# A change to a kernel

A Trainium2 kernel in raw Bass. Each change is traced through the code before it is run; then its result is given, and at the end why.

## The inputs

From the reference program:

~~~python
kernel_name = 'mk_flamingo_gated_d1_seqx_r4_68bb3c'
~~~

The reference program's inputs, by name, type and shape:

~~~text
x: float32 [16, 112, 512]
ctx_512: float32 [16, 375, 128]
g_xattn: float32 [1]
g_ffn: float32 [1]
L0_xattn_Wq: float32 [2048, 512]
L0_xattn_w_kc_q: float32 [16, 128, 384]
L0_xattn_w_kc_kv: float32 [16, 128, 128]
L0_xattn_W_qr: float32 [16, 384, 64]
L0_xattn_W_kr: float32 [16, 128, 64]
L0_xattn_Wo: float32 [512, 2048]
L0_ffn_gate_w: float32 [64, 512]
L0_ffn_gu_w: float32 [64, 256, 512]
L0_ffn_dp_w: float32 [64, 512, 128]
L0_ffn_sh_gate_w: float32 [128, 512]
L0_ffn_sh_up_w: float32 [128, 512]
L0_ffn_sh_down_w: float32 [512, 128]
L0_ffn_sh_gate1_w: float32 [1, 512]
~~~

## The kernel

This version passes the check below. Parts that the changes do not touch are left out, as marked.

~~~python
from contextlib import ExitStack
import numpy as np
import concourse.bass as bass
from concourse import mybir
F32 = mybir.dt.float32
F32R = mybir.dt.float32r
I32 = mybir.dt.int32
U32 = mybir.dt.uint32
ALU = mybir.AluOpType
ACT = mybir.ActivationFunctionType
AX_X = mybir.AxisListType.X
B, S, C = 16, 112, 512
L, D = 375, 128
H, K, Q, R = 16, 128, 384, 64
E, I, TOP = 64, 128, 8
EPS = 1e-5
P = 128
CJ = C // P
QC = 3
# ... lines 20 to 23 left out
GB = 4
NG = B // GB
GT = GB * S
ROWS = H * S
RT = ROWS // P
# ... lines 29 to 73 left out
NBK = -(-RT // 4)
TB = 4
TURN_LAG, ATTEND_LAG = 4, 2
ROPE_STEPS = ("cos", "sin left", "sin right", "add", "high", "low")
# ... lines 78 to 84 stand in the diff
SCATTERS = {"scatter low": range(TOP // 2), "scatter high": range(TOP // 2, TOP),
            **{f"scatter {k}": range(k, k + 1) for k in range(TOP)}}
NR = 16
# ... lines 88 to 93 left out
NF, NO, NX, NW, NV, NP = 3, 4, 8, 2, 4, 4
V_LATE_WEIGHTS, V_LATE_TOKENS = range(NV, NV + 6), range(NV + 6, NV + 9)
V_LATE = range(NV, NV + 9)
LAST_RING = [h for h in range(H) if h not in V_LATE]
# ... lines 98 to 103 left out
def left_over(g):
    return [*range((g + 1) * GB - LEFT[g], (g + 1) * GB)]
def slots(g, i):
    at = START[LEFT[g]][i]
    whole = {"turn": at + 2, "router": at + 4, "choose": at + 5, "rank": at + 7, "place": at + 8}
    if g:
        whole.update({f"scatter {k}": at + 9 + k for k in range(TOP)})
    return {"stats": max(0, at - 2), "norm": max(1, at - 1), **(whole if i < GB - LEFT[g] else {})}
def between(g, slot):
    if g == 0:
        return []
    if g == 2 and slot in BEHIND_FILL_AT:
        n = BEHIND_FILL_AT.index(slot)
# ... lines 117 to 120 left out
def held(p):
    if p == NG:
        return [B - 3, B - 2]
    return left_over(p - 1) if p else []
# ... lines 125 to 131 stand in the diff
LATE = {HALF + 1: ("norm", FIRST_LATE), HALF + 2: ("turn", FIRST_LATE), HALF + 3: ("norm", FIRST_LATE + 1),
        HALF + 4: ("router", FIRST_LATE), HALF + 5: ("choose", FIRST_LATE), HALF + 6: ("norm", FIRST_LATE + 2),
        HALF + 7: ("rank", FIRST_LATE), HALF + 8: ("place", FIRST_LATE), HALF + 9: ("scatter low", FIRST_LATE),
        HALF + 11: ("scatter high", FIRST_LATE)}
LAST = B - 1
END = [(step, LAST) for step in ("keep", "stats", "norm", "turn", "router", "choose", "rank", "place", "order",
# ... lines 138 to 140 left out
def rope_done(m):
    return ROPES * (m // QC) + (2, 4, 7)[m % QC]
def scaled_by(n):
    g, t = n // (GB * RT), n % (GB * RT) + 2
    if g == NG - 1 and HALF <= t:
        if n % 2 and t - HALF in POOL_FREE:
# ... lines 147 to 150 left out
for _n in range(B * RT):
    SCALED[_n] = scaled_by(_n), sum(scaled_by(m) == scaled_by(_n) for m in range(_n + 1))
def route_banks(b):
    if b == LAST:
# ... lines 155 to 163 stand in the diff
    return min(TB * blk + TB - 1, RT - 1)
def attend_at(t):
    i = t - TURN_LAG - ATTEND_LAG
# ... lines 167 to 169 left out
    return (b, tile // TB) if tile % TB == TB - 1 or tile == RT - 1 else None
# ... lines 171 to 177 left out
def rows_put(x):
    return sum(TILES[y][1] for y in range(x % NY, x + 1, NY))
def build(nc, a, out):
    with ExitStack() as ctx:
        def kept(name, shape, dt=F32):
            return ctx.enter_context(nc.sbuf_tensor(name, shape, dt))
        def sem(name):
            return ctx.enter_context(nc.semaphore(name))
        bank = [ctx.enter_context(nc.psum_tensor(f"bank{i}", [P, 512], F32)) for i in range(8)]
# ... lines 187 to 199 left out
        before = kept("before", [S, S])
# ... lines 201 to 220 left out
        tanh_g = kept("tanh_g", [P, 2])
# ... lines 222 to 228 left out
        def sb(name, shape, dt=F32):
            return att_ctx.enter_context(nc.sbuf_tensor(name, shape, dt))
        with ExitStack() as late_ctx:
            v_late = [[late_ctx.enter_context(nc.sbuf_tensor(f"v_late{h}{p}", [D, C], F32R)) for p in "hl"]
# ... lines 233 to 242 left out
        v_w = [[sb(f"v_w{i}{p}", [D, C], F32R) for p in "hl"] for i in range(2)]
# ... lines 244 to 246 left out
        with ExitStack() as late_ctx:
            v_late += [[late_ctx.enter_context(nc.sbuf_tensor(f"v_late{h}{p}", [D, C], F32R)) for p in "hl"]
# ... lines 249 to 256 left out
        row_max = sb("row_max", [P, NP])
# ... lines 258 to 273 left out
        with ExitStack() as turn_ctx:
            def turn_sb(name, shape, dt=F32):
                return turn_ctx.enter_context(nc.sbuf_tensor(name, shape, dt))
# ... lines 277 to 280 left out
        prob = [sb(f"prob{i}", [P, L]) for i in range(NP)]
        prob_t = [[sb(f"prob_t{i}{p}", [LP, LJ, TB * P], F32R) for p in "hl"] for i in range(2)]
        q_t = [sb(f"q_t{p}", [D, GB, H, S], F32R) for p in "hl"]
        def q_rows(part, b, at, width):
            return q_t[part][:, b % GB, :, :].rearrange("d h s -> d (h s)")[:, at:at + width]
        att_ctx.close()
        with ExitStack() as expert_ctx:
            def expert_sb(name, shape, dt=F32):
                return expert_ctx.enter_context(nc.sbuf_tensor(name, shape, dt))
# ... lines 290 to 331 left out
        s_v_late = sem("s_v_late")
# ... lines 333 to 338 left out
        s_vl = [sem(f"s_vl{i}") for i in range(NV)]
# ... lines 340 to 345 left out
        s_ql, s_rope, s_radd = sem("s_ql"), sem("s_rope"), sem("s_radd")
        s_qd, s_qd_hi, s_qd_lo = sem("s_qd"), sem("s_qd_hi"), sem("s_qd_lo")
        s_krope, s_kt, s_kt_hi, s_kt_lo = sem("s_krope"), sem("s_kt"), sem("s_kt_hi"), sem("s_kt_lo")
        s_score, s_max, s_exp, s_inv = sem("s_score"), sem("s_max"), sem("s_exp"), sem("s_inv")
        s_scaled = {who: sem(f"s_scaled_{who}") for who in ("act", "pool", "dve")}
# ... lines 351 to 356 stand in the diff
        s_base_st = [sem(f"s_base_st{i}") for i in range(2)]
        s_slots = [sem(f"s_slots{i}") for i in range(NROWS + 2)]
        s_blank = sem("s_blank")
# ... lines 360 to 370 left out
        lp = {n: sem(f"s_loop_{n}") for n in ("load", "found", "own", "next", "to", "rows", "turn", "turned",
                                              "gu", "tanh", "half", "inner", "down", "y", "stored")}
        s_loop_put = sem("s_loop_put_dma")
        s_sh_tr, s_sh_out, s_sh_tanh, s_sh_wt, s_sh_v, s_sh_w = s_qp, s_qd, s_hk_hi, s_qd_hi, s_hk_lo, s_qd_lo
        s_p_pair, s_p_add, s_p_sum, s_base_in = s_radd, s_xlow, s_x2, s_zero
        s_p_out, p_out_from = s_x[:NC], 16 * B // NX
        def wait_attention_over(eng):
            eng.wait_ge(s_route, NR * B)
# ... lines 379 to 397 left out
        def sync(sp):
# ... lines 399 to 434 left out
            def reload_wcq(n):
                if H <= n < NQ:
                    sp.wait_ge(s_ql, QC * (n - 1))
# ... lines 438 to 464 left out
            def store_v(h):
                sp.wait_ge(s_v_lo, h + 1)
                for p in range(2):
                    sp.dma_start(v_dram[h, p], v_w[h % 2][p][:].bitcast(F32)).then_inc(s_v_st[h % 2], 16)
            def load_v(n):
                if n < NG * H + len(LAST_RING):
                    h = n % H if n < NG * H else LAST_RING[n - NG * H]
                    if n >= NV:
                        sp.wait_ge(s_o, n - NV + 1)
# ... lines 474 to 477 left out
                    for p in range(2):
                        sp.dma_start(v_w[n % NV][p][:].bitcast(F32), v_dram[h, p]).then_inc(s_vl[n % NV], 16)
            def load_v_late():
# ... lines 481 to 485 left out
                for h in V_LATE:
                    for p in range(2):
                        sp.dma_start(v_late[h - V_LATE[0]][p][:].bitcast(F32), v_dram[h, p]).then_inc(s_v_late, 16)
# ... lines 489 to 495 left out
            def load_early():
                sp.wait_ge(s_o, NG * H)
# ... lines 498 to 504 left out
            def finish(step, b):
                if step == "norm":
                    sp.wait_ge(s_nm2, b + 1)
                    i = row_buffer(b)
                    sp.dma_start(xn2_dram[b * S:(b + 1) * S, :], rows[i][:, 0:C]).then_inc(s_xn2_st[i], 16)
                    sp.dma_start(base[b * S:(b + 1) * S, :], x_sb[b % NX][:]).then_inc(s_base_st[b // GB % 2], 16)
# ... lines 511 to 638 left out
            def load_parts(i):
                if i >= NC:
                    sp.wait_ge(s_p_pair, QC * NQ + i - NC + 1)
# ... lines 642 to 652 left out
        def tensor(pe):
            def products(out_ap, weights, moving, first, last):
                (wh, wl), (mh, ml) = weights, moving
                pe.matmul(out_ap, wh, mh, start=first, stop=False)
                pe.matmul(out_ap, wh, ml, start=False, stop=False)
                return pe.matmul(out_ap, wl, mh, start=False, stop=last)
            def turn_x(b):
                pe.wait_ge(s_nm1, b + 1)
                if b >= GB:
# ... lines 662 to 664 left out
                    if b % GB == 0 and b > GB:
                        pe.wait_ge(s_route, NR * (b - GB - LEFT[b // GB - 2]))
# ... lines 667 to 670 left out
            def turn_context(b):
# ... lines 672 to 678 left out
                elif b == B - GB + 1:
                    pe.wait_ge(s_route, NR * (B - GB - LEFT[NG - 2]))
# ... lines 681 to 685 left out
            def project(g, h):
# ... lines 687 to 691 left out
                    pe.wait_ge(s_wq_lo, n + 1)
                if h:
                    pe.wait_ge(s_hk_lo, n)
# ... lines 695 to 703 stand in the diff
                m.then_inc(s_qp, 1)
            def latent(g, h):
                n = g * H + h
# ... lines 707 to 709 left out
                    pe.wait_ge(s_wcq_hi, n + 1)
                    pe.wait_ge(s_wcq_lo, n + 1)
                pe.wait_ge(s_hk_lo, n + 1)
# ... lines 713 to 718 stand in the diff
                        pe.wait_ge(s_rope, rope_done(m - 4))
                    products(bank[1 + m % 4][0:QW, 0:GT], [w[:, c * QW:(c + 1) * QW] for w in wcq_s[n % 2]],
                             [x[:] for x in q_hk[h % 2]], True, True).then_inc(s_ql, 1)
            def fold_m(h):
# ... lines 723 to 725 left out
                for c in range(QC):
# ... lines 727 to 736 left out
            def to_context(g, h):
# ... lines 738 to 742 left out
                if h:
                    pe.wait_ge(s_qd_lo, n)
                for c in range(QC):
                    pe.wait_ge(s_radd, QC * n + c + 1)
                    m = pe.matmul(bank[5][:, 0:GT], m_w[n % NW][:, c, :], q_rope[h % 2][:, c, :],
                                  start=(c == 0), stop=(c == QC - 1))
                m.then_inc(s_qd, 1)
            def score_tile(g, b, t):
# ... lines 751 to 761 stand in the diff
                bk = 3 + n % 2
                who, value = SCALED[n]
                pe.wait_ge(s_scaled[who], value)
                if n >= 2:
                    pe.wait_ge(s_pt_lo, n - 1)
                if n == (B - GB) * RT + HALF - TURN_LAG:
                    pe.wait_ge(s_x2, B - GB + 1)
                    pe.wait_ge(s_x2t, B - GB)
                for j in range(LJ):
                    m = pe.transpose(bank[bk][0:LP, j * P:(j + 1) * P], prob[n % NP][:, j * LP:(j + 1) * LP], ident[:])
                m.then_inc(s_pt, 1)
            def attend(g, b, blk):
                n, width = b * NBK + blk, min(TB, RT - TB * blk) * P
                bk = 5 + n % 2
                pe.wait_ge(s_pt_lo, b * RT + block_end(blk) + 1)
                if blk == 0:
# ... lines 778 to 783 stand in the diff
                    pe.wait_ge(s_x2, B - 1)
                for j in range(LJ):
# ... lines 786 to 820 stand in the diff
                        pe.wait_ge(s_kt_lo, B)
                        pe.wait_ge(s_route, NR * b)
                    elif b in left_over(b // GB) or b > B - GB:
                        pe.wait_ge(s_x2t, b)
                    elif b < B - GB:
                        pe.wait_ge(s_route, NR * (b - 1) + R_RANKED)
                    for j in range(CJ):
                        m = pe.transpose(bank[turned][:, j * S:(j + 1) * S], rows[row_buffer(b)][:, j * P:(j + 1) * P],
                                         ident[0:S, 0:S])
                    m.then_inc(s_x2tr, 1)
                if step == "router":
                    pe.wait_ge(s_x2t, b + 1)
                    if 0 < b < B - GB and b not in left_over(b // GB):
                        pe.wait_ge(s_route, NR * (b - 1) + R_MASK)
                    if b in left_over(NG - 2):
                        pe.wait_ge(s_kt_lo, B)
                    for j in range(CJ):
                        m = pe.matmul(bank[logits][0:S, 0:E], xn2_t[:, j, :], token_w[:, j, 0:E],
# ... lines 839 to 844 stand in the diff
                if step == "order":
                    pe.wait_ge(s_route, NR * b + R_COUNT)
                    pe.matmul(bank[6][0:E, 0:P], count[:], ones[:], start=True, stop=True)
                    pe.matmul(bank[6][0:E, P:P + E], ones[:, 0:E], count[:], start=True, stop=True).then_inc(s_total, 1)
                    pe.wait_ge(s_ranked, 5)
                    pe.matmul(bank[7][:, 0:E], number[:], at_place[:], start=True, stop=True)
                    pe.matmul(bank[7][:, E:2 * E], total[:], at_place[:], start=True, stop=True).then_inc(s_total, 1)
# ... lines 852 to 854 left out
            for g in range(NG):
                for h in range(H + 2):
# ... lines 857 to 860 left out
                    if 1 <= h <= H:
                        latent(g, h - 1)
                    if g == 0 and h == CONTEXT_AT:
# ... lines 864 to 869 stand in the diff
                        fold_v(h - FOLD_AT)
                    for step, b in between(g, 2 * h + 1):
                        finish(step, b)
# ... lines 873 to 882 stand in the diff
                        turn_tile(g * GB + (t - TURN_LAG) // RT, (t - TURN_LAG) % RT)
# ... lines 884 to 896 stand in the diff
                size, tiles = TILES[x]
                pe.wait_ge(s_xg[x % NXE], 16 * (x // NXE + 1))
                for t in range(tiles):
# ... lines 900 to 906 left out
            def inner(x):
# ... lines 908 to 910 left out
                for bk, at in ((3, 0), (4, I)):
                    if x:
                        pe.wait_ge(s_inner, 4 * (x - 1) + (1 if bk == 3 else 2))
                    for j in range(CJ):
                        m = products(bank[bk][:, 0:cap], [w[:, j, at:at + I] for w in w_gu_s[x % 2]],
# ... lines 916 to 933 left out
            def body(eng, r, x):
# ... lines 935 to 937 left out
                m.then_inc(lp["turn"], 1)
# ... lines 939 to 983 left out
        def vector(dve):
# ... lines 985 to 1003 left out
            def turn_context(b):
                high, low = kv_t[b % 2]
                dve.wait_ge(s_kt_hi, b + 1)
                dve.tensor_tensor(low[:, 0:L], bank[7][:, 0:L], high[:, 0:L], ALU.subtract).then_inc(s_kt_lo, 1)
# ... lines 1008 to 1019 left out
            def latent(n):
                rope, half = q_rope[n % 2], QW // 2
                for c in range(QC):
# ... lines 1023 to 1029 left out
                    if n >= 1:
                        dve.wait_ge(s_radd, QC * (n - 1) + other + 1)
                    src = bank[1 + m % 4][:, 0:GT].rearrange("p (b s) -> p b s", b=GB)
                    dve.tensor_tensor(rope[:, c, :].rearrange("p (b s) -> p b s", b=GB), src,
                                      cos_q[:, c, :].unsqueeze(1).to_broadcast([QW, GB, S]), ALU.mult).then_inc(s_rope, 1)
                    for at, to, size in ((0, 0, QW),) if c < 2 else ((0, half, half), (half, 0, half)):
                        table = sin_q[at:at + size, other, :].unsqueeze(1).to_broadcast([size, GB, S])
                        dve.tensor_tensor(q_sin[to:to + size, other, :].rearrange("p (b s) -> p b s", b=GB),
                                          src[at:at + size], table, ALU.mult).then_inc(s_rope, 1)
            def to_context(n):
                h = n % H
                dve.wait_ge(s_qd_hi, n + 1)
                dve.tensor_tensor(q_t[1][:, :, h, :], bank[5][:, 0:GT].rearrange("p (b s) -> p b s", b=GB),
                                  q_t[0][:, :, h, :], ALU.subtract).then_inc(s_qd_lo, 1)
            def score_tile(n):
                i = n % NP
# ... lines 1046 to 1052 stand in the diff
                if n >= NP:
                    who, value = SCALED[n - NP]
                    dve.wait_ge(s_scaled[who], value)
                dve.reciprocal(row_inv[:, i:i + 1], row_sum[:, i:i + 1]).then_inc(s_inv, 1)
            def normalise(n):
                i = n % NP
                if SCALED[n][0] == "dve":
                    dve.wait_ge(s_inv, n + 1)
                    dve.tensor_scalar(prob[i][:], prob[i][:], row_inv[:, i:i + 1], None, ALU.mult)\
                       .then_inc(s_scaled["dve"], 1)
            def split_low(b, t):
                n = b * RT + t
                high, low = (p[:, :, (t % TB) * P:(t % TB + 1) * P] for p in prob_t[(b * NBK + t // TB) % 2])
                dve.wait_ge(s_pt_hi, n + 1)
                dve.tensor_tensor(low, bank[3 + n % 2][0:LP, 0:LJ * P].rearrange("p (j r) -> p j r", j=LJ), high,
                                  ALU.subtract).then_inc(s_pt_lo, 1)
            def keep_context(b, blk):
                n, width = b * NBK + blk, min(TB, RT - TB * blk) * P
                dve.wait_ge(s_ctx_hi, n + 1)
                dve.tensor_tensor(q_rows(1, b, blk * TB * P, width), bank[5 + n % 2][:, 0:width],
                                  q_rows(0, b, blk * TB * P, width), ALU.subtract).then_inc(s_ctx_lo, 1)
            def stats_x2(b):
                st = ln_stats[b % GB]
                dve.wait_ge(s_x2, b + 1)
                if b >= GB:
                    dve.wait_ge(s_nm2, b - GB + 1)
                dve.bn_stats(st[:, 0:6], x_sb[b % NX][:]).then_inc(s_bn2, 1)
# ... lines 1080 to 1086 stand in the diff
                    if p == NG - 1:
# ... lines 1088 to 1096 stand in the diff
                row = rows[row_buffer(b)]
                dve.wait_ge(s_token, b + 1)
                if b:
                    dve.wait_ge(s_route, at)
                dve.max(top[:], lg).then_inc(s_route, 1)
                dve.wait_ge(s_route, at + R_TOP)
                dve.max_index(top_i[:], top[:], lg).then_inc(s_route, 1)
                dve.match_replace(out=left[:], in_to_replace=top[:], in_values=lg, imm_value=-3.4028235e38)\
                   .then_inc(s_route, 1)
                dve.wait_ge(s_route, at + R_LEFT)
                dve.tensor_tensor(mask[:], left[:], lg, ALU.not_equal).then_inc(s_route, 1)
                dve.tensor_copy(row[:, ID_AT:W_AT].rearrange("s (a k) -> s a k", a=2),
                                top_i[:].unsqueeze(1).to_broadcast([S, 2, TOP])).then_inc(s_route, 1)
                dve.tensor_scalar(small[:, 0:1], top[:, 0:1], -1.0, None, ALU.mult).then_inc(s_route, 1)
                dve.wait_ge(s_route, at + R_CHOSEN)
                each = [S, TOP, E]
                dve.tensor_tensor(scratch_e[:], expert[:].unsqueeze(1).to_broadcast(each),
                                  row[:, ID_AT:ID_AT + TOP].unsqueeze(2).to_broadcast(each), ALU.is_equal).then_inc(s_route, 1)
                dve.wait_ge(s_weigh, b + 1)
                dve.reciprocal(small[:, 2:3], small[:, 1:2]).then_inc(s_route, 1)
                dve.wait_ge(s_route, at + R_EACH + 1)
                dve.tensor_tensor(small[:, 3:4], small[:, 2:3], tanh_g[0:S, 1:2], ALU.mult).then_inc(s_route, 1)
                dve.wait_ge(s_route, at + R_EACH + 2)
                dve.tensor_scalar(row[:, W_AT:TO_AT], raised[:], small[:, 3:4], None, ALU.mult).then_inc(s_route, 1)
                dve.tensor_scalar(row[:, TO_AT:RW], own_row[:], float(b * S * KY), None, ALU.add).then_inc(s_route, 1)
            def put_in_place(b):
                at, ranks = NR * b, bank[route_banks(b)[2]][0:S, 0:E]
                dve.wait_ge(s_rank, b + 1)
                dve.tensor_tensor(rank_sb[:], ranks, expert_entries[:], ALU.add).then_inc(s_route, 1)
                dve.wait_ge(s_route, at + R_RANKED)
                dve.tensor_tensor(scratch_e[:], scratch_e[:], rank_sb[:].unsqueeze(1).to_broadcast([S, TOP, E]), ALU.mult)\
                   .then_inc(s_route, 1)
                dve.wait_ge(s_route, at + R_RANKED + 1)
                dve.tensor_reduce(place[:], scratch_e[:], AX_X, ALU.add).then_inc(s_route, 1)
                dve.wait_ge(s_route, at + R_RANKED + 2)
                dve.tensor_copy(pos_i[row_buffer(b)][:], place[:]).then_inc(s_route, 1)
                dve.tensor_tensor(count[:], count[:], mask[:], ALU.add).then_inc(s_route, 1)
            def finish(step, b):
                if step == "keep":
                    keep_x2(b)
                if step == "stats":
                    stats_x2(b)
                if step == "norm":
                    st = ln_stats[b % GB]
                    i, earlier = row_buffer(b), row_before(b)
                    if earlier is not None:
                        dve.wait_ge(s_x2tr, earlier + 1)
                        dve.wait_ge(s_xn2_st[i], 16 * row_uses(earlier))
                        dve.wait_ge(s_slots[i], 16 * TOP * row_uses(earlier))
                    dve.wait_ge(s_rs2, 2 * (b + 1))
                    dve.tensor_scalar(rows[i][:, 0:C], x_sb[b % NX][:], st[:, 6:7], st[:, 0:1], ALU.subtract, ALU.mult)\
                       .then_inc(s_nm2, 1)
                if step == "choose":
                    choose(b)
                if step == "place":
                    put_in_place(b)
                if step == "order":
                    dve.wait_ge(s_total, 1)
                    dve.tensor_copy(total[:], bank[6][0:E, 0:P]).then_inc(s_ranked, 1)
                    dve.tensor_tensor(key_own[:], bank[6][0:E, 0:1], lower_own[:], ALU.add).then_inc(s_ranked, 1)
                    dve.tensor_tensor(key[:], bank[6][0:E, P:P + E], lower_first[:], ALU.add).then_inc(s_ranked, 1)
                    dve.wait_ge(s_ranked, 3)
                    dve.tensor_scalar(left[0:E, :], key[:], key_own[:], 0.0, ALU.is_gt, ALU.add, accum_out=place_of[:])\
                       .then_inc(s_ranked, 1)
                    dve.wait_ge(s_ranked, 4)
                    dve.tensor_scalar(at_place[:], expert[0:E, :], place_of[:], None, ALU.is_equal).then_inc(s_ranked, 1)
                    dve.wait_ge(s_total, 2)
                    dve.tensor_copy(order[:], bank[7][0:1, 0:E]).then_inc(s_order, 1)
                    dve.tensor_copy(order_f[:], bank[7][:, 0:E]).then_inc(s_order, 1)
            dve.wait_ge(s_first, 32)
            for part in (*kv_t[0], *kv_t[1]):
                dve.tensor_scalar(part[:, L:L + 1], ident[:, 0:1], 0.0, None, ALU.mult).then_inc(s_pad, 1)
# ... lines 1169 to 1177 left out
            for g in range(NG):
                for h in range(H + 2):
# ... lines 1180 to 1185 left out
                    if 1 <= h <= H:
                        latent(g * H + h - 1)
                    if g == 0 and h == CONTEXT_AT:
# ... lines 1189 to 1194 stand in the diff
                        finish(step, b)
                if g == 0:
                    fold_v(H - 1)
                    dve.wait_ge(s_late, LATE_LOADED)
                for t in range(GB * RT + ALL_LAGS):
# ... lines 1200 to 1206 stand in the diff
                            choose(b)
                            put_in_place(b)
                        project_out(NG - 1)
                    if g == NG - 1 and LATE.get(t):
                        finish(*LATE.get(t))
                    if attend_at(t - 1):
                        b, blk = attend_at(t - 1)
                        keep_context(g * GB + b, blk)
                    if 0 <= t - 2 < GB * RT:
                        normalise(n - 2)
                    if 0 <= t - TURN_LAG < GB * RT:
                        split_low(g * GB + (t - TURN_LAG) // RT, (t - TURN_LAG) % RT)
# ... lines 1219 to 1237 left out
            dve.tensor_scalar(excess[:], excess[:], (TR - 1) / 2, 1.0 / TR, ALU.add, ALU.mult).then_inc(s_rounds, 1)
            dve.wait_ge(s_rounds, 2)
            dve.tensor_reduce(most[:, 0:1], excess[:], AX_X, ALU.max).then_inc(s_rounds, 1)
            dve.wait_ge(s_rounds, 3)
            dve.tensor_scalar(most[:, 1:2], most[:, 0:1], ROUND, -ROUND, ALU.add, ALU.add).then_inc(s_rounds, 1)
# ... lines 1243 to 1246 left out
            def turn(x):
# ... lines 1248 to 1261 left out
            def inner(x):
# ... lines 1263 to 1270 left out
                dve.scalar_tensor_tensor(both, half, 0.5, bank[4][:, 0:cap], ALU.mult, ALU.mult).then_inc(s_inner, 1)
# ... lines 1272 to 1277 left out
            def find_own(x):
# ... lines 1279 to 1287 left out
                dve.scalar_tensor_tensor(found[0:size, 0:n, :], row[:, :, ID_AT:W_AT], order_f[0:size, x:x + 1],
                                         row[:, :, W_AT:RW], ALU.is_equal, ALU.mult).then_inc(s_own, 1)
# ... lines 1290 to 1300 left out
            dve.tensor_scalar(l_room, bank[7][0:1, E:2 * E], float(-TR), 0.0, ALU.add, ALU.max).then_inc(s_rounds, 1)
            dve.tensor_scalar(l_first, bank[7][0:1, 0:E], float(SPAN), None, ALU.mult).then_inc(s_rounds, 1)
# ... lines 1303 to 1305 left out
            dve.tensor_tensor(starts[:], l_at, l_first, ALU.add).then_inc(s_rounds, 1)
# ... lines 1307 to 1313 left out
            def body(eng, r, x):
                row, at_x = x_g[0][0:TR, 0, :], bass.ds(x, 1)
                take(eng, "load", 32)
                eng.scalar_tensor_tensor(found[0:TR, 0, :], row[:, ID_AT:W_AT], order_f[0:TR, at_x], row[:, W_AT:RW],
                                         ALU.is_equal, ALU.mult).then_inc(lp["found"], 1)
# ... lines 1319 to 1326 left out
                eng.tensor_tensor(starts[:, at_x], l_at[:, at_x], l_first[:, at_x], ALU.add).then_inc(lp["to"], 1)
# ... lines 1328 to 1330 left out
                eng.scalar_tensor_tensor(e_half[0][:, 0:TR], e_tanh[0][:, 0:TR], 1.0, bank[2][:, 0:TR], ALU.add,
                                         ALU.mult).then_inc(lp["half"], 1)
                take(eng, "half")
                eng.scalar_tensor_tensor(e_inner[0][:, 0:TR], e_half[0][:, 0:TR], 0.5, bank[3][:, 0:TR], ALU.mult,
                                         ALU.mult).then_inc(lp["inner"], 1)
            behind_loop(dve, body)
            def shared_product(i):
# ... lines 1338 to 1342 left out
                dve.scalar_tensor_tensor(sh_v[i % 2][:], sh_t[i % 2][:], 1.0, gate, ALU.add, ALU.mult).then_inc(s_sh_v, 1)
# ... lines 1344 to 1348 left out
            def add_six(i):
                k = p_in[i % NC]
                dve.wait_ge(s_p_in[i % NC], 16 * (i // NC + 1))
                dve.tensor_tensor(k[:, 0:4, :], k[:, 0:4, :], k[:, 4:8, :], ALU.add).then_inc(s_p_add, 1)
                dve.wait_ge(s_p_add, B + 2 * i + 1)
                dve.tensor_tensor(k[:, 0:2, :], k[:, 0:2, :], k[:, 2:4, :], ALU.add).then_inc(s_p_add, 1)
            def add_base(i):
                o = p_sum[i % NC]
                dve.wait_ge(s_p_pair, QC * NQ + i + 1)
                dve.wait_ge(s_sh_out, NQ + i + 1)
                dve.tensor_tensor(o[:], o[:], bank[5 + i % 3][:], ALU.add).then_inc(s_p_sum, 1)
            AHEAD = 2
            dve.tensor_scalar(tanh_quarter[:], tanh_g[:, 1:2], 0.25, None, ALU.mult).then_inc(s_pad, 1)
# ... lines 1362 to 1369 left out
        def scalar(act):
# ... lines 1371 to 1376 left out
            def high_context(b):
                act.wait_ge(s_krope, 6 * b + 4)
                if b >= 2:
                    act.wait_ge(s_ctx, NBK * (b - 1))
                act.activation(kv_r[b % 2][0][:], kv_full[:], ACT.Copy).then_inc(s_krope, 1)
            def turn_context(b):
# ... lines 1383 to 1385 left out
                act.activation(kv_t[b % 2][0][:, 0:L], bank[7][:, 0:L], ACT.Copy).then_inc(s_kt_hi, 1)
# ... lines 1387 to 1393 left out
            def split_wcq(n):
                if n < H:
                    act.wait_ge(s_wcq_ld[n % NW], 16 * (n // NW + 1))
                    if n >= 2:
                        act.wait_ge(s_ql, QC * (n - 1))
                        act.wait_ge(s_wcq_st[n % 2], 32 * (n // 2))
                    act.activation(wcq_s[n % 2][0][:], wcq[n % NW][:], ACT.Copy).then_inc(s_wcq_hi, 1)
            def project(n):
                act.wait_ge(s_qp, n + 1)
                if n >= 2:
                    act.wait_ge(s_ql, QC * (n - 1))
                act.activation(q_hk[n % 2][0][:], bank[0][:, 0:GT], ACT.Copy).then_inc(s_hk_hi, 1)
            def to_context(n):
                g, h = divmod(n, H)
                act.wait_ge(s_qd, n + 1)
                if h == 0 and g:
                    act.wait_ge(s_o, g * H)
                act.activation(q_t[0][:, :, h, :], bank[5][:, 0:GT].rearrange("p (b s) -> p b s", b=GB), ACT.Copy)\
                   .then_inc(s_qd_hi, 1)
            def fold_m(h):
# ... lines 1414 to 1417 left out
                act.activation(m_w[h % NW][:], bank[6][0:QW, 0:QC * D].rearrange("p (c d) -> p c d", d=D), ACT.Copy)\
                   .then_inc(s_m_copy, 1)
            def exponentials(n):
                i = n % NP
                act.wait_ge(s_max, n + 1)
# ... lines 1423 to 1429 stand in the diff
                if SCALED[n][0] == "act":
                    act.wait_ge(s_inv, n + 1)
                    act.activation(prob[i][:], prob[i][:], ACT.Copy, scale=row_inv[:, i:i + 1])\
                       .then_inc(s_scaled["act"], 1)
            def split_high(b, t):
                n, blk = b * RT + t, b * NBK + t // TB
                act.wait_ge(s_pt, n + 1)
                if blk >= 2:
                    act.wait_ge(s_ctx, blk - 1)
                act.activation(prob_t[blk % 2][0][:, :, (t % TB) * P:(t % TB + 1) * P],
                               bank[3 + n % 2][0:LP, 0:LJ * P].rearrange("p (j r) -> p j r", j=LJ), ACT.Copy)\
                   .then_inc(s_pt_hi, 1)
            def keep_context(b, blk):
                n, width = b * NBK + blk, min(TB, RT - TB * blk) * P
                act.wait_ge(s_ctx, n + 1)
                act.activation(q_rows(0, b, blk * TB * P, width), bank[5 + n % 2][:, 0:width], ACT.Copy)\
                   .then_inc(s_ctx_hi, 1)
            def fold_v(h):
# ... lines 1448 to 1450 left out
                act.activation(v_w[h % 2][0][:], bank[7][:], ACT.Copy).then_inc(s_v_hi, 1)
            def finish(step, b):
                if step == "turn":
                    act.wait_ge(s_x2tr, b + 1)
                    if b:
                        act.wait_ge(s_token, b)
                    act.activation(xn2_t[:], bank[route_banks(b)[0]][:, 0:CJ * S].rearrange("p (j s) -> p j s", j=CJ),
                                   ACT.Copy).then_inc(s_x2t, 1)
                if step == "choose":
                    act.wait_ge(s_route, NR * b + R_SHIFT)
                    act.activation(raised[:], top[:], ACT.Exp, bias=small[:, 0:1], accum_out=small[:, 1:2])\
                       .then_inc(s_weigh, 1)
# ... lines 1463 to 1465 left out
            for g in range(NG):
                for h in range(H + 2):
# ... lines 1468 to 1473 left out
                    if g == 0 and h == CONTEXT_AT - 1:
                        high_context(0)
                    if g == 0 and h == CONTEXT_AT:
# ... lines 1477 to 1482 stand in the diff
                        fold_v(h - FOLD_AT)
                    for step, b in between(g, 2 * h + 1):
                        finish(step, b)
                if g == 0:
                    act.wait_ge(s_late, LATE_LOADED)
                    act.activation(tanh_g[:], gates[:], ACT.Tanh).then_inc(s_tanh, 1)
                for t in range(GB * RT + ALL_LAGS):
                    n = g * GB * RT + t
                    if g == NG - 1 and t == HALF:
                        for b in held(NG - 1):
                            finish("turn", b)
                            finish("choose", b)
                    if g == NG - 1 and LATE.get(t):
                        finish(*LATE.get(t))
                    if attend_at(t - 1):
                        b, blk = attend_at(t - 1)
# ... lines 1499 to 1505 stand in the diff
                    if t < GB * RT:
                        b, i = g * GB + t // RT, t % RT
                        if i == 7 and b + GB < B:
                            turn_x(b + GB)
                        if ROPE_AT.get(i) == "high" and b + 1 < B:
# ... lines 1511 to 1513 left out
                for b in held(g if g < NG - 1 else NG):
                    finish("turn", b)
                    finish("choose", b)
            for step, b in END:
                finish(step, b)
            act.wait_ge(s_route, NR * B)
            def turn(x):
# ... lines 1521 to 1596 left out
        def gpsimd(pool):
            def spread(st, s_bn, s_rs, b):
                pool.wait_ge(s_bn, 2 * (b + 1))
                pool.tensor_scalar(st[:, 0:1], st[:, 7:8], EPS, None, ALU.add).then_inc(s_rs, 1)
# ... lines 1601 to 1607 left out
            def rope_context(b, step):
                hd = D // 2
                if step == "cos":
# ... lines 1611 to 1616 left out
                    pool.tensor_tensor(kv_full[:], kv_raw[:], cos_k[:], ALU.mult).then_inc(s_krope, 1)
                if step == "sin left":
                    pool.tensor_tensor(kv_tmp[:, :, 0:hd], kv_raw[:, :, hd:D], sin_k[:, :, 0:hd], ALU.mult).then_inc(s_krope, 1)
                if step == "sin right":
                    pool.tensor_tensor(kv_tmp[:, :, hd:D], kv_raw[:, :, 0:hd], sin_k[:, :, hd:D], ALU.mult).then_inc(s_krope, 1)
                if step == "add":
                    pool.wait_ge(s_krope, 6 * b + 3)
                    pool.tensor_tensor(kv_full[:], kv_full[:], kv_tmp[:], ALU.add).then_inc(s_krope, 1)
# ... lines 1625 to 1628 left out
            def latent(n):
                o = q_rope[n % 2]
                for c in range(QC):
                    pool.wait_ge(s_rope, ROPES * n + (4, 4, 7)[c])
                    pool.tensor_tensor(o[:, c, :], o[:, c, :], q_sin[:, c, :], ALU.add).then_inc(s_radd, 1)
# ... lines 1634 to 1639 left out
            def project_out(p):
                if p == NG - 1:
                    for b in PASSES[p]:
                        spread(ln_stats[b % GB], s_bn2, s_rs2, b)
            def finish(step, b):
                if step == "stats":
                    spread(ln_stats[b % GB], s_bn2, s_rs2, b)
                for k in SCATTERS.get(step, ()):
                    i = row_buffer(b)
                    if k % (TOP // 2) == 0:
                        pool.wait_ge(s_route, NR * b + R_POS)
                        pool.wait_ge(s_zero, 16 * E)
                    pool.indirect_dma_start(slot_rows, bass.IndirectOffsetOnAxis(ap=pos_i[i][:, k:k + 1], axis=0),
                                            rows[i][:], None).then_inc(s_slots[i], 16)
# ... lines 1654 to 1719 left out
            for i in range(CT):
# ... lines 1721 to 1724 left out
                pool.tensor_tensor(p_sum[i % NC][:], k[:, 0, :], k[:, 1, :], ALU.add).then_inc(s_p_pair, 1)
# ... lines 1726 to 1734 left out
    cut = lambda w: np.asarray(w).T.reshape(CJ, P, -1).transpose(1, 0, 2)
# ... lines 1736 to 1764 left out
~~~

## The check

Each version is built for the chip and then run in the instruction-level simulator with its race detector on. The run must end, and the outputs must be finite and agree with the reference within bounds. A version can fail by a data race, a semaphore race, a deadlock, NaN or inf, wrong values, a read of memory that it has not written, or a refusal by the build. The simulator fills memory that was never written with NaN and refuses most reads of bytes that still belong to an earlier tile. The race detector takes semaphore waits and drains, with what follows from them, as order. Queue order serves between TensorE's matmuls and transposes, except in the row-tile case below; on another engine it does not order a compute instruction's write after an earlier compute instruction's read, whatever the distance. It also counts as data races, when nothing orders them, two engines on one PSUM bank and 32-partition quadrant, reads included; two matmuls from different row tiles of one tiling mode into one bank and quadrant; and two Pool instructions in which different Q7 cores both read or both write the same 16 partitions, the cores being counted from each operand's start partition. A wait on an engine's compute instruction covers its earlier compute instructions. Most reads of SBUF or PSUM bytes last written under another tensor's name are refused, padding included.

## Change 1, to the kernel above

~~~diff
--- before.py
+++ after.py
@@ -78,7 +78,11 @@
 ROPE_AT = {5 + n: step for n, step in enumerate(ROPE_STEPS)}
 ALL_LAGS = TURN_LAG + ATTEND_LAG + 1
 HALF = (GB - 1) * RT + ALL_LAGS
+EARLY_SCORES = 3
+OUT_BANK = (7, 0, 1, 2)
+EARLY_HEADS = ({1: (0,), 3: (1,)}, {1: (0, 1), 3: (2, 3)})
 PASSES = [tuple(range(g * GB, (g + 1) * GB)) for g in range(NG - 1)] + [(B - 4, B - 3, B - 2), (B - 1,)]
+LAST_OF_PASS = [batches[-1] for batches in PASSES]
 STORE_LAG = 4
 LEFT = (2, 2, 1, 0)
 START = {2: (0, 12, 20, 28), 1: (0, 9, 18, 28)}
@@ -125,7 +129,7 @@
 def beside(p, h):
     at = {NG - 1: ({"turn": 0, "router": 2, "rank": 6},),
           NG: ({"turn": 0, "router": 1, "rank": 5}, {"turn": 3, "router": 6, "rank": 11})}.get(
-              p, ({"turn": 0, "router": 1, "rank": 3}, {"turn": 2, "router": 4, "rank": 7}))
+              p, ({"turn": 2, "router": 3, "rank": 5}, {"turn": 4, "router": 6, "rank": 9}))
     return [(step, b) for b, heads in zip(held(p), at) for step, head in heads.items() if head == h]
 LATE_LOADED = 16 * 13
 FIRST_LATE = B - GB
@@ -155,9 +159,21 @@
         return 4, 5, 3
     if b in left_over(NG - 2):
         return 3, 7, 7
-    if b in left_over(b // GB) or b in held(NG):
+    if b in held(NG):
         return 0, 1 + b % 2, 3
+    if b in left_over(b // GB):
+        return 3, 5 + b % 2, 4
     return 7, 7 if b >= B - GB else 6, 7
+def out_bank(b):
+    return OUT_BANK[b % GB] if b < B - GB else 4 + b % GB
+def score_bank(n):
+    return n % (GB * RT) % 3
+def blocks_for(h):
+    return ((h + 1) * S - 1) // (TB * P) + 1
+def heads_in(t):
+    return min(H, (t * P + P - 1) // S + 1)
+def early_heads(g, t):
+    return EARLY_HEADS[g == NG - 1].get(t - GB * RT, ())
 def x_bank(b):
     return 4 + b if b < GB else 7
 def block_end(blk):
@@ -351,6 +367,7 @@
         s_pt, s_pt_hi, s_pt_lo = sem("s_pt"), sem("s_pt_hi"), sem("s_pt_lo")
         s_ctx, s_ctx_hi, s_ctx_lo = sem("s_ctx"), sem("s_ctx_hi"), sem("s_ctx_lo")
         s_v_hi, s_v_lo, s_o, s_x2 = sem("s_v_hi"), sem("s_v_lo"), sem("s_o"), sem("s_x2_made")
+        s_out = sem("s_out")
         s_x2tr, s_x2t, s_route = sem("s_x2tr"), sem("s_x2t"), sem("s_route")
         s_token, s_rank, s_weigh = sem("s_token"), sem("s_rank"), sem("s_weigh")
         s_xn2_st = [sem(f"s_xn2_st{i}") for i in range(NROWS + 2)]
@@ -695,9 +712,7 @@
                 else:
                     pe.wait_ge(s_xlow, (g + 1) * GB)
                     if g:
-                        pe.wait_ge(s_exp, g * GB * RT)
-                    if g >= 2:
-                        pe.wait_ge(s_route, NR * (g - 1) * GB)
+                        pe.wait_ge(s_x2, (g - 1) * GB + OUT_BANK.index(0) + 1)
                 for j in range(CJ):
                     m = products(bank[0][:, 0:GT], [w[:, j, :] for w in wq_s[n % 2]],
                                  [x[:, j, :, :].rearrange("p b s -> p (b s)") for x in xn_t], j == 0, j == CJ - 1)
@@ -713,6 +728,8 @@
                 if h == 0 and g:
                     pe.wait_ge(s_pt_lo, g * GB * RT)
                     pe.wait_ge(s_x2, g * GB)
+                    if g >= 2:
+                        pe.wait_ge(s_route, NR * (g - 1) * GB)
                 for c in range(QC):
                     m = QC * n + c
                     if m >= 4:
@@ -751,11 +768,14 @@
                 n = b * RT + t
                 if t == 0:
                     pe.wait_ge(s_kt_lo, b + 1)
-                    if b % GB == 0:
-                        pe.wait_ge(s_qd_lo, (g + 1) * H)
-                if n >= 3:
+                if b % GB == 0:
+                    pe.wait_ge(s_qd_lo, g * H + heads_in(t))
+                if b % GB == 0 and t < EARLY_SCORES:
+                    if t:
+                        pe.wait_ge(s_rope, rope_done(QC * (g + 1) * H - 5 + t))
+                else:
                     pe.wait_ge(s_exp, n - 2)
-                products(bank[n % 3][:, 0:L + 1], [q_rows(p, b, t * P, P) for p in range(2)],
+                products(bank[score_bank(n)][:, 0:L + 1], [q_rows(p, b, t * P, P) for p in range(2)],
                          [k[:] for k in kv_t[b % 2]], True, True).then_inc(s_score, 1)
             def turn_tile(b, t):
                 n = b * RT + t
@@ -778,6 +798,8 @@
                     pe.wait_ge(s_krope, 6 * (b + 1))
                 if n >= 2:
                     pe.wait_ge(s_ctx_lo, n - 1)
+                if b % GB == 0 and blk == 0:
+                    pe.wait_ge(s_qd_lo, (g + 1) * H)
                 if b % GB == 0 and blk == 0 and g:
                     pe.wait_ge(s_route, NR * (g * GB - LEFT[g - 1]))
                 if n == (B - 1) * NBK:
@@ -786,35 +808,43 @@
                     m = products(bank[bk][:, 0:width], [k[:, j, :] for k in kv_r[b % 2]],
                                  [p[:, j, 0:width] for p in prob_t[n % 2]], j == 0, j == LJ - 1)
                 m.then_inc(s_ctx, 1)
-            def project_out(p):
+            def out_head(p, h):
                 batches = PASSES[p]
-                pe.wait_ge(s_ctx_lo, NBK * (batches[-1] + 1))
-                if p < NG - 1:
-                    pe.wait_ge(s_pt_lo, RT * (batches[-1] + 1))
+                if p == NG - 1:
+                    if h == 0:
+                        pe.wait_ge(s_ctx_lo, NBK * (batches[-1] + 1))
+                        pe.wait_ge(s_pt_lo, RT * batches[0] + HALF - TURN_LAG)
+                else:
+                    pe.wait_ge(s_ctx_lo, NBK * batches[-1] + blocks_for(h))
+                if p < NG - 1 and h == 0:
+                    pe.wait_ge(s_exp, RT * (batches[-1] + 1))
                     pe.wait_ge(s_kt_lo, batches[-1] + 2)
                     pe.wait_ge(s_xlow, batches[-1] + GB + 1)
-                elif p == NG - 1:
-                    pe.wait_ge(s_pt_lo, RT * batches[0] + HALF - TURN_LAG)
+                if p == NG and h == 0:
+                    pe.wait_ge(s_exp, RT * B)
+                    pe.wait_ge(s_route, NR * (B - GB + 1))
+                for step, b in beside(p, h):
+                    finish(step, b)
+                if p == NG and h in V_LATE:
+                    pe.wait_ge(s_v_late, 32 * len(V_LATE))
+                    v_h = v_late[h - V_LATE[0]]
                 else:
-                    pe.wait_ge(s_route, NR * (B - GB + 1))
-                for h in range(H):
-                    for step, b in beside(p, h):
-                        finish(step, b)
-                    if p == NG and h in V_LATE:
-                        pe.wait_ge(s_v_late, 32 * len(V_LATE))
-                        v_h = v_late[h - V_LATE[0]]
-                    else:
-                        n = p * H + h if p < NG else p * H + LAST_RING.index(h)
-                        pe.wait_ge(s_vl[n % NV], 32 * (n // NV + 1))
-                        v_h = v_w[n % NV]
-                    for b in batches:
-                        m = products(bank[4 + b % GB][0:S, :], [q[:, b % GB, h, :] for q in q_t],
-                                     [v[:] for v in v_h], h == 0, h == H - 1)
-                    m.then_inc(s_o, 1)
+                    n = p * H + h if p < NG else p * H + LAST_RING.index(h)
+                    pe.wait_ge(s_vl[n % NV], 32 * (n // NV + 1))
+                    v_h = v_w[n % NV]
+                for b in batches:
+                    m = products(bank[out_bank(b)][0:S, :], [q[:, b % GB, h, :] for q in q_t],
+                                 [v[:] for v in v_h], h == 0, h == H - 1)
+                    if h == H - 1 and b != batches[-1]:
+                        m.then_inc(s_out, 1)
+                m.then_inc(s_o, 1)
             def finish(step, b):
                 turned, logits, ranks = route_banks(b)
                 if step == "turn":
                     pe.wait_ge(s_nm2, b + 1)
+                    if b in left_over(b // GB) and b < B - GB - LEFT[NG - 2]:
+                        pe.wait_ge(s_pt_lo, RT * (b // GB + 2) * GB)
+                        pe.wait_ge(s_ctx_lo, NBK * (b // GB + 2) * GB)
                     if b % GB == 0 and b < B - GB:
                         pe.wait_ge(s_x2, b + GB)
                     elif b == B - GB:
@@ -839,6 +869,8 @@
                                       start=(j == 0), stop=(j == CJ - 1))
                     m.then_inc(s_token, 1)
                 if step == "rank":
+                    if b == held(NG)[0]:
+                        pe.wait_ge(s_pt_lo, RT * B)
                     pe.wait_ge(s_route, NR * b + R_MASK)
                     pe.matmul(bank[ranks][0:S, 0:E], before[:], mask[:], start=True, stop=False)
                     pe.matmul(bank[ranks][0:S, 0:E], ones[:, 0:S], count[:], start=False, stop=True).then_inc(s_rank, 1)
@@ -864,6 +896,8 @@
                         turn_context(0)
                     for step, b in between(g, 2 * h):
                         finish(step, b)
+                    for t in {H: (0,), H + 1: (1, 2)}.get(h, ()):
+                        score_tile(g, g * GB, t)
                     if h >= 2:
                         to_context(g, h - 2)
                     if g == 0 and h >= FOLD_AT:
@@ -873,10 +907,11 @@
                 if g == 0:
                     pe.wait_ge(s_late, LATE_LOADED)
                 for t in range(GB * RT + ALL_LAGS):
-                    if t < GB * RT:
+                    if EARLY_SCORES <= t < GB * RT:
                         score_tile(g, g * GB + t // RT, t % RT)
                     if g == NG - 1 and t == HALF:
-                        project_out(NG - 1)
+                        for h in range(H):
+                            out_head(NG - 1, h)
                     if g == NG - 1 and LATE.get(t):
                         finish(*LATE.get(t))
                     if 0 <= t - TURN_LAG < GB * RT:
@@ -884,13 +919,16 @@
                     if attend_at(t):
                         b, blk = attend_at(t)
                         attend(g, g * GB + b, blk)
+                    for h in early_heads(g, t):
+                        out_head(g if g < NG - 1 else NG, h)
                     if t < GB * RT:
                         b, i = g * GB + t // RT, t % RT
                         if i == 7 and b + GB < B:
                             turn_x(b + GB)
                         if i == 11 and b + 1 < B:
                             turn_context(b + 1)
-                project_out(g if g < NG - 1 else NG)
+                for h in range(max(h for heads in EARLY_HEADS[g == NG - 1].values() for h in heads) + 1, H):
+                    out_head(g if g < NG - 1 else NG, h)
             for step, b in END:
                 finish(step, b)
             def turn(x):
@@ -1046,7 +1084,7 @@
                 dve.wait_ge(s_score, n + 1)
                 if n >= NP:
                     dve.wait_ge(s_exp, n - NP + 1)
-                dve.tensor_reduce(row_max[:, i:i + 1], bank[n % 3][:, 0:L], AX_X, ALU.max, negate=True).then_inc(s_max, 1)
+                dve.tensor_reduce(row_max[:, i:i + 1], bank[score_bank(n)][:, 0:L], AX_X, ALU.max, negate=True).then_inc(s_max, 1)
             def reciprocals(n):
                 i = n % NP
                 dve.wait_ge(s_exp, n + 1)
@@ -1080,7 +1118,6 @@
                 dve.wait_ge(s_bn2, 2 * b + 1)
                 dve.bn_aggr(st[:, 6:8], st[:, 0:6]).then_inc(s_bn2, 1)
             def project_out(p):
-                dve.wait_ge(s_o, (p + 1) * H)
                 for b in PASSES[p]:
                     if b != LAST:
                         keep_x2(b)
@@ -1088,9 +1125,13 @@
                         stats_x2(b)
             def keep_x2(b):
                 x = x_sb[b % NX]
+                if b in LAST_OF_PASS:
+                    dve.wait_ge(s_o, (LAST_OF_PASS.index(b) + 1) * H)
+                else:
+                    dve.wait_ge(s_out, b + 1 - sum(last < b for last in LAST_OF_PASS))
                 if b == 0:
                     dve.wait_ge(s_tanh, 1)
-                dve.scalar_tensor_tensor(x[:], bank[4 + b % GB][0:S, :], tanh_g[0:S, 0:1], x[:], ALU.mult, ALU.add)\
+                dve.scalar_tensor_tensor(x[:], bank[out_bank(b)][0:S, :], tanh_g[0:S, 0:1], x[:], ALU.mult, ALU.add)\
                    .then_inc(s_x2, 1)
             def choose(b):
                 at, lg = NR * b, bank[route_banks(b)[1]][0:S, 0:E]
@@ -1189,6 +1230,9 @@
                         turn_context(0)
                     for step, b in between(g, 2 * h):
                         finish(step, b)
+                    if h == H + 1:
+                        for t in range(EARLY_SCORES):
+                            score_tile(g * GB * RT + t)
                     if h >= 2:
                         to_context(g * H + h - 2)
                     for step, b in between(g, 2 * h + 1):
@@ -1200,7 +1244,7 @@
                     n = g * GB * RT + t
                     if 0 <= t - 2 < GB * RT:
                         reciprocals(n - 2)
-                    if t < GB * RT:
+                    if EARLY_SCORES <= t < GB * RT:
                         score_tile(n)
                     if g == NG - 1 and t == HALF:
                         for b in held(NG - 1):
@@ -1423,7 +1467,7 @@
                 if n >= NP:
                     act.wait_ge(s_pt, n - NP + 1)
                     act.wait_ge(s_inv, n - NP + 1)
-                act.activation(prob[i][:], bank[n % 3][:, 0:L], ACT.Exp, bias=row_max[:, i:i + 1],
+                act.activation(prob[i][:], bank[score_bank(n)][:, 0:L], ACT.Exp, bias=row_max[:, i:i + 1],
                                accum_out=row_sum[:, i:i + 1]).then_inc(s_exp, 1)
             def normalise(n):
                 i = n % NP
@@ -1477,6 +1521,9 @@
                         turn_context(0)
                     for step, b in between(g, 2 * h):
                         finish(step, b)
+                    if h == H + 1:
+                        for t in range(EARLY_SCORES):
+                            exponentials(g * GB * RT + t)
                     if h >= 2:
                         to_context(g * H + h - 2)
                     if g == 0 and h >= FOLD_AT:
@@ -1499,7 +1546,7 @@
                         keep_context(g * GB + b, blk)
                     if 0 <= t - TURN_LAG < GB * RT:
                         split_high(g * GB + (t - TURN_LAG) // RT, (t - TURN_LAG) % RT)
-                    if 0 <= t - 1 < GB * RT:
+                    if EARLY_SCORES <= t - 1 < GB * RT:
                         exponentials(n - 1)
                     if 0 <= t - 2 < GB * RT:
                         normalise(n - 2)
~~~

### Trace

1. Hunks in order.
- Constants `EARLY_SCORES`, `OUT_BANK`, `EARLY_HEADS`, `LAST_OF_PASS`.
- `beside`: heads for held batches of passes 1 and 2.
- `route_banks`: left-over batches move to banks 3, 5/6, 4; new helpers `out_bank`, `score_bank`, `blocks_for`, `heads_in`, `early_heads`.
- New semaphore `s_out`.
- PE `project`: waits s_x2 instead of s_exp/s_route. PE `latent`: takes over the s_route wait.
- PE `score_tile`: new bank and waits. PE `attend`: s_qd_lo wait.
- `project_out` becomes `out_head(p, h)`; `finish("turn")` and `finish("rank")` gain waits.
- PE loops: scores 0 to 2 in the head loop, some out heads inside the tile loop.
- DVE: `score_bank`, per-batch waits in `keep_x2`, early score tiles.
- ACT: `score_bank`, early `exponentials`.

2. Sizes: RT=14, GB*RT=56, NBK=4, ALL_LAGS=7, HALF=49. The tile loop runs t=0..62. PASSES are 0-3, 4-7, 8-11, 12-14 and 15.

3. Does resetting the score bank break reuse? `score_bank(n)` is t%3 within a group; from t=3 on `s_exp, n - 2` covers tile n-3, the last user of that bank. Batches 1 to 3 of a group take the same else branch. Closed.

4. Early score 0 goes to bank 0 at h=16. Its last writer is project 15, and `pe.wait_ge(s_hk_lo, n + 1)` in latent(g,15) precedes it on PE. For t=1 the wait is `rope_done(48(g+1)-4)`, whose m uses bank 1+0=1; t=2 waits for m=-3, bank 2. Both are the last users of their banks.

5. Are the q rows ready? `heads_in(0)`=127//112+1=2, `heads_in(1)`=255//112+1=3, `heads_in(2)`=383//112+1=4. Rows 0..127 touch heads 0 and 1, and rows 256..383 touch heads 2 and 3. The counts fit, and `to_context` has issued far enough by h=16. The attend block 0 wait on (g+1)*H keeps attend from overwriting bank 5 before the last heads are read from it.

6. Is `kt_lo` for group 0 available at h=16? It depends on `CONTEXT_AT`, left out. The early exponentials write prob[0..2] inside the head loop, over bytes once held by `turn_ctx` tensors; their names and last readers are also left out. Neither can be decided from the printed lines.

7. Early exponentials in later groups: n=56 needs s_pt 53 and s_inv 53, n=58 needs 55 and 55; all belong to the previous group, already turned. DVE and ACT both run them at h=17, after DVE latent(15) at h=16. PE issues scores 1 and 2 at h=17 before to_context(15). No circular wait here.

8. s_out values: passes 0 to 2 give three each, pass 3 gives two. Batch 0 waits 1, batch 4 waits 5-1=4, batch 8 waits 9-2=7, batch 12 waits 13-3=10, batch 13 waits 11. Batch 14 waits s_o 64 and batch 15 waits s_o 80. These match the issue order.

9. Out banks 7,0,1,2 in pass p<3 start at t=57. `s_exp RT*(last+1)` frees 0 to 2; kt_lo and xlow free 7. Turn tiles stay on 3/4 and attend on 5/6. For head 0, ctx_lo must be 4*last+1: block 0 of the last batch is attended at t=6+42+3=51 and kept by DVE at t=52. Available.

10. Next group: project(g,0) waits s_x2 4(g-1)+2, which is the batch whose bank is 0. latent(g,0) waits all x2 and s_route 64(g-1), covering the held batches' banks 3 to 6 before latent and to_context use them. The held turn waits for all pt_lo and ctx_lo of its pass, 112 and 32 for b=2. Closed.

11. Does the final pass survive being split? `EARLY_HEADS[True]` is `{1: (0, 1), 3: (2, 3)}`, so in g=3 at t=57 PE runs `out_head(4, 0)` and `out_head(4, 1)`. Head 0 waits s_exp 224: ACT issues exponentials(223) at t=56, available. It waits s_route 16*13=208: DVE place(12) is at HALF+8=57, before split_low on DVE, and its rank matmul was at t=56. Available. `beside(4, 0)` gives turn of 13 into bank 0; norm 13 ran at HALF+3=52. PE issues the transpose.

12. Head 1: `beside(4, 1)` gives ("router", 13) from `{"turn": 0, "router": 1, "rank": 5}`. PE router begins `pe.wait_ge(s_x2t, b + 1)`, value 14. Who raises s_x2t to 14? The printed increment is in ACT `finish("turn", b)`, one per batch. `LATE` has a turn only for batch 12. The block at t==HALF handles `held(NG - 1)`=[11]. `END` handles batch 15. Batches 13 and 14 are done by `for b in held(g if g < NG - 1 else NG)`, which stands after ACT's tile loop.

13. Can ACT leave its tile loop while PE stands in t=57? At t=58 ACT runs `split_high` for tile 54 of the group, n=168+54=222, with `act.wait_ge(s_pt, n + 1)`, value 223. PE's last turn tile, at t=57 before the heads, was 53, giving s_pt 222. Tile 54 is issued by PE at t=58, behind the router wait. So PE waits for s_x2t 14 from ACT, and ACT waits for s_pt 223 from PE.

14. Could another engine or an omitted line break the cycle? DVE has no printed s_x2t increment. The omission at 1511 to 1513 is three lines directly after ACT's `high` test in the tile loop, where high_context and turn_context of b+1 belong; t=57 and 58 are outside its `t < GB * RT` guard. The Trainium skill's PSUM page describes the ScalarE queue as strict FIFO, so the later turn of 13 cannot pass split_high. In the old code project_out(NG) followed PE's whole tile loop, so s_pt was complete before any such wait.

15. Do passes 0 to 2 share this fault? Their early heads are 0 and 1, while the new `beside` starts turns at head 2, after the loop. They are clear of it. Pass 3 at HALF has ACT's matching block at t==HALF.

16. Weighing: the PE/ACT cycle in group 3 at t=57 holds on every schedule. The hidden overlay of prob and the value of `CONTEXT_AT` are only possible faults; the bank moves close by steps 3 to 10. The forecast is that the run stops in the last group with PE on s_x2t 14 and ACT on s_pt 223, a deadlock.

Verdict before the run: it deadlocks (chance of passing: 4 in 100).

### Result

The version deadlocked.

~~~text
DeadlockException: Deadlock detected!
simulate(): machine quiescent with 31 timeline(s) still parked — deadlock:
  core 0 I-1291: parked on SemWait { wait: SyncWait { sync_type: semaphore, id: 186, ant_name: Some("s_o"), wait_mode: sem_ge_imm, wait_value: Some(66), wait_reg: None }, receive_overhead_ns: 0 }
  core 0 I-17476: parked on SemWait { wait: SyncWait { sync_type: semaphore, id: 179, ant_name: Some("s_pt_hi"), wait_mode: sem_ge_imm, wait_value: Some(223), wait_reg: None }, receive_overhead_ns: 7 }
  core 0 I-21966: parked on SemWait { wait: SyncWait { sync_type: semaphore, id: 178, ant_name: Some("s_pt"), wait_mode: sem_ge_imm, wait_value: Some(223), wait_reg: None }, receive_overhead_ns: 4 }
  core 0 I-24998: parked on SemWait { wait: SyncWait { sync_type: semaphore, id: 191, ant_name: Some("s_route"), wait_mode: sem_ge_imm, wait_value: Some(223), wait_reg: None }, receive_overhead_ns: 8 }
  core 0 I-9899: parked on SemWait { wait: SyncWait { sync_type: semaphore, id: 190, ant_name: Some("s_x2t"), wait_mode: sem_ge_imm, wait_value: Some(14), wait_reg: None }, receive_overhead_ns: 29 }
[cut]
~~~

## Trying a fix

Steps 12 and 13 found this cycle: I-9899 is PE's router of 13 at s_x2t 14, and I-21966 is ACT's split_high at s_pt 223. Printed EARLY_HEADS also reaches head 3, whose turn of 14 waits for the same s_x2t 14, so both beside entries must move past the loop.

~~~diff
--- before.py
+++ after.py
@@ -129,5 +129,5 @@
 def beside(p, h):
     at = {NG - 1: ({"turn": 0, "router": 2, "rank": 6},),
-          NG: ({"turn": 0, "router": 1, "rank": 5}, {"turn": 3, "router": 6, "rank": 11})}.get(
+          NG: ({"turn": 0, "router": 4, "rank": 5}, {"turn": 4, "router": 6, "rank": 11})}.get(
               p, ({"turn": 2, "router": 3, "rank": 5}, {"turn": 4, "router": 6, "rank": 9}))
     return [(step, b) for b, heads in zip(held(p), at) for step, head in heads.items() if head == h]
~~~

Heads 0 to 3 then need no ACT turn behind the tile loop. At head 4 PE has issued every turn_tile and attend, so ACT can leave its loop and raise s_x2t to 14; router 13 still precedes turn 14 there, and both orders with rank 13 and router 14 are kept. The four early heads remain. A hidden race over the early prob writes, or a later wait in left-out lines, is the remaining risk. Chance of passing: 77 in 100.

The patched version passed the check.

The run confirms that no wait parks the machine and that the checker finds no race or wrong value; the patched version was not run on a chip. The patch cures the fault and keeps all four early heads. It gives up the router at head 1 and the turn at head 3. Neither move was tested alone. "Must move" is too strong: `EARLY_HEADS` cut to head 0 in the last group would also put both behind the loop.

## Why change 1 failed

Deciding rule, from the code: a wait inside one engine's loop may not need an increment that another engine issues only after a wait fed by what the first engine issues later, behind its own wait. ScalarE's strict FIFO is from the Trainium skill's PSUM page. Before the change `project_out(NG)` followed PE's whole tile loop in the last group, which protected the same table. A chip would hang as well; not run there.

The trace in hindsight. Steps 12 and 13 decided it, and both hold. Step 6 left open `CONTEXT_AT` and the overlay of prob on `turn_ctx` bytes, which rest on left-out lines. Step 14 guessed what the three omitted ACT lines hold; the parked router agrees with it. The pass of the patched version, which keeps the early scores and the bank moves, settles the doubts of step 6 for the checker only.

To carry over. When part of a sequence is moved into an earlier loop on one engine, look up every step keyed to the moved indices and check that the partner engine issues its answering increment before any of its waits that only work behind the moved step can satisfy.
